# Hand-synchronised fp32 row-dot, scale and shift kernel with a four-slot load, compute and store pipeline

A Trainium2 kernel in raw Bass, reviewed for correctness before it was run.

## The reference

~~~python
import numpy as np
import jax
import jax.numpy as jnp
def _softmax(x, axis=-1):
    return jax.nn.softmax(x, axis=axis)
def _gelu(x):
    return jax.nn.gelu(x, approximate=True)
def _silu(x):
    return jax.nn.silu(x)
def _sigmoid(x):
    return jax.nn.sigmoid(x)
def _layernorm(x, axis=-1, eps=1e-5):
    m = jnp.mean(x, axis=axis, keepdims=True)
    v = jnp.var(x, axis=axis, keepdims=True)
    return (x - m) / jnp.sqrt(v + eps)
def _scatter_add(tgt, idx, src, axis=0):
    return tgt.at[idx].add(src)
def _segment_sum(src, seg, n):
    return jax.ops.segment_sum(src, seg, n)
kernel_name = 'mk_rec_standalone_d1_rec_27464e'
def setup_inputs(seed: int = 0):
    np.random.seed(seed)
    _w = jnp.asarray
    def _rec_inputs():
        import jax
        import jax.numpy as jnp
        _rk = jax.random.key(seed)
        r_initial = -0.000125008 + 0.999885 * jax.random.normal(jax.random.fold_in(_rk, 1), (16384, 2048), jnp.float32)
        r_X = -1.52775e-05 + 0.999936 * jax.random.normal(jax.random.fold_in(_rk, 2), (16384, 2048), jnp.float32)
        return r_initial, r_X
    r_initial, r_X = _rec_inputs()
    def _L0_rec_setup():
        import jax, jax.numpy as jnp
        import numpy as np
        B, D = (16384, 2048)
        key = jax.random.key(seed)
        k1, k2, k3 = jax.random.split(key, 3)
        stdv = 1.0 / np.sqrt(D)
        initial = jax.random.normal(k1, (B, D), dtype=jnp.float32)
        X = jax.random.normal(k2, (B, D), dtype=jnp.float32)
        alphas = jax.random.uniform(k3, (D, 1), dtype=jnp.float32, minval=-stdv, maxval=stdv)
        bias = jnp.zeros((D,), dtype=jnp.float32)
        return {'initial': initial, 'X': X, 'alphas': alphas, 'bias': bias}
    _L0_rec_all = _L0_rec_setup()
    _L0_rec_in = {k: v for k, v in _L0_rec_all.items() if k in ('alphas', 'bias', )}
    del _L0_rec_all
    return {
        "r_initial": r_initial,
        "r_X": r_X,
        "L0_rec_alphas": _L0_rec_in["alphas"],
        "L0_rec_bias": _L0_rec_in["bias"],
    }
def reference(r_initial, r_X, L0_rec_alphas, L0_rec_bias):
    import jax
    import jax.numpy as jnp
    def _L0_rec_ref(initial, X, alphas, bias):
        import jax, jax.numpy as jnp
        import numpy as np
        B, D = (16384, 2048)
        scale = X @ alphas
        return initial * scale + X + bias
    y = _L0_rec_ref(r_initial, r_X, L0_rec_alphas, L0_rec_bias)
    return y
_drawn_inputs = setup_inputs
def setup_inputs(seed=0):
    import zlib
    import numpy as np
    out = dict(_drawn_inputs(seed))
    spreads = {'L0_rec_bias': (0.0, 0.1)}
    factors = {}
    for name, (base, spread) in spreads.items():
        noise = np.random.default_rng([zlib.crc32(name.encode()), seed]).standard_normal(out[name].shape)
        drawn = base * np.exp(spread * noise) if base else spread * noise
        out[name] = jnp.asarray(drawn.astype(out[name].dtype))
    for name, factor in factors.items():
        out[name] = (out[name] * factor).astype(out[name].dtype)
    return out
~~~

## The kernel

A first version; none has passed the check yet.

The kernel computes `initial * (X @ alphas) + X + bias` in fp32 over 64 tiles of 256 rows, with per-engine programs and explicit semaphores. TensorE broadcasts alphas and bias to all 128 partitions of PSUM once, using a one-row matmul against ones. For each row block, VectorE takes the dot product with an accumulator output, adds the bias to X in place, and mixes in `initial` with one `scalar_tensor_tensor`. SP loads and ACT stores run through four slots, so transfers overlap with compute.

~~~python
from contextlib import ExitStack
import concourse.bass as bass
from concourse import mybir
from concourse.alu_op_type import AluOpType as ALU
F32 = mybir.dt.float32
PARTITIONS = 128
ROWS = 2
SLOTS = 4
BANK = 512
DMA_DONE = 16
def rec_scale_program(nc, initial, X, alphas, bias, out):
    B, D = X.shape
    TILE_ROWS = PARTITIONS * ROWS
    TILES = B // TILE_ROWS
    BANKS = D // BANK
    assert B % TILE_ROWS == 0 and D % BANK == 0 and TILES % SLOTS == 0 and 2 * BANKS <= 8
    PASSES = TILES // SLOTS
    with ExitStack() as ctx:
        def sbuf(name, shape):
            return ctx.enter_context(nc.sbuf_tensor(name, shape, F32))
        def sem(name):
            return ctx.enter_context(nc.semaphore(name))
        x_tiles = sbuf("x_tiles", [PARTITIONS, SLOTS, ROWS, D])
        init_tiles = sbuf("init_tiles", [PARTITIONS, SLOTS, ROWS, D])
        products = sbuf("products", [PARTITIONS, D])
        scales = sbuf("scales", [PARTITIONS, SLOTS, ROWS])
        ones = sbuf("ones", [1, PARTITIONS])
        alphas_row = sbuf("alphas_row", [1, D])
        bias_row = sbuf("bias_row", [1, D])
        alphas_all = ctx.enter_context(nc.psum_tensor("alphas_all", [PARTITIONS, D], F32))
        bias_all = ctx.enter_context(nc.psum_tensor("bias_all", [PARTITIONS, D], F32))
        alphas_loaded, bias_loaded = sem("alphas_loaded"), sem("bias_loaded")
        ones_ready = sem("ones_ready")
        alphas_spread, bias_spread = sem("alphas_spread"), sem("bias_spread")
        x_loaded = [sem(f"x_loaded{s}") for s in range(SLOTS)]
        init_loaded = [sem(f"init_loaded{s}") for s in range(SLOTS)]
        stored = [sem(f"stored{s}") for s in range(SLOTS)]
        dots_done = sem("dots_done")
        shifts_done = sem("shifts_done")
        mixes_done = sem("mixes_done")
        def x_dram(row0):
            return X[bass.ds(row0, TILE_ROWS), :].rearrange("(p r) d -> p r d", p=PARTITIONS)
        def init_dram(row0):
            return initial[bass.ds(row0, TILE_ROWS), :].rearrange("(p r) d -> p r d", p=PARTITIONS)
        def out_dram(row0):
            return out[bass.ds(row0, TILE_ROWS), :].rearrange("(p r) d -> p r d", p=PARTITIONS)
        block = ctx.enter_context(nc.Block())
        @block.sync
        def _(sp):
            sp.dma_start(alphas_row[:], alphas.rearrange("d a -> a d")).then_inc(alphas_loaded, DMA_DONE)
            sp.dma_start(bias_row[:], bias.rearrange("(a d) -> a d", a=1)).then_inc(bias_loaded, DMA_DONE)
            for s in range(SLOTS):
                sp.dma_start(x_tiles[:, s], x_dram(s * TILE_ROWS)).then_inc(x_loaded[s], DMA_DONE)
                sp.dma_start(init_tiles[:, s], init_dram(s * TILE_ROWS)).then_inc(init_loaded[s], DMA_DONE)
            with sp.Fori(1, PASSES) as n:
                for s in range(SLOTS):
                    row0 = n * (SLOTS * TILE_ROWS) + s * TILE_ROWS
                    sp.wait_ge(mixes_done, n * (SLOTS * ROWS) + (s + 1 - SLOTS) * ROWS)
                    sp.dma_start(x_tiles[:, s], x_dram(row0)).then_inc(x_loaded[s], DMA_DONE)
                    sp.wait_ge(stored[s], n * DMA_DONE)
                    sp.dma_start(init_tiles[:, s], init_dram(row0)).then_inc(init_loaded[s], DMA_DONE)
        @block.tensor
        def _(pe):
            pe.wait_ge(ones_ready, 1)
            pe.wait_ge(alphas_loaded, DMA_DONE)
            for b in range(BANKS):
                cols = slice(b * BANK, (b + 1) * BANK)
                nc.tensor.matmul(alphas_all[:, cols], ones[:], alphas_row[:, cols],
                                 start=True, stop=True).then_inc(alphas_spread, 1)
            pe.wait_ge(bias_loaded, DMA_DONE)
            for b in range(BANKS):
                cols = slice(b * BANK, (b + 1) * BANK)
                nc.tensor.matmul(bias_all[:, cols], ones[:], bias_row[:, cols],
                                 start=True, stop=True).then_inc(bias_spread, 1)
        @block.vector
        def _(dve):
            nc.vector.memset(ones[:], 1.0).then_inc(ones_ready, 1)
            dve.wait_ge(alphas_spread, BANKS)
            dve.wait_ge(bias_spread, BANKS)
            with dve.Fori(0, PASSES) as n:
                for s in range(SLOTS):
                    dve.wait_ge(x_loaded[s], n * DMA_DONE + DMA_DONE)
                    for r in range(ROWS):
                        done = n * (SLOTS * ROWS) + (s * ROWS + r)
                        nc.vector.tensor_tensor_reduce(
                            out=products[:], in0=x_tiles[:, s, r], in1=alphas_all[:], scale=1.0,
                            scalar=0.0, op0=ALU.mult, op1=ALU.add,
                            accum_out=scales[:, s, r:r + 1]).then_inc(dots_done, 1)
                        nc.vector.tensor_tensor(x_tiles[:, s, r], x_tiles[:, s, r], bias_all[:],
                                                ALU.add).then_inc(shifts_done, 1)
                        if r == 0:
                            dve.wait_ge(init_loaded[s], n * DMA_DONE + DMA_DONE)
                        dve.wait_ge(dots_done, done + 1)
                        dve.wait_ge(shifts_done, done + 1)
                        nc.vector.scalar_tensor_tensor(
                            out=init_tiles[:, s, r], in0=init_tiles[:, s, r],
                            scalar=scales[:, s, r:r + 1], in1=x_tiles[:, s, r],
                            op0=ALU.mult, op1=ALU.add).then_inc(mixes_done, 1)
        @block.scalar
        def _(act):
            with act.Fori(0, PASSES) as n:
                for s in range(SLOTS):
                    act.wait_ge(mixes_done, n * (SLOTS * ROWS) + (s + 1) * ROWS)
                    act.dma_start(out_dram(n * (SLOTS * TILE_ROWS) + s * TILE_ROWS),
                                  init_tiles[:, s]).then_inc(stored[s], DMA_DONE)
            for s in range(SLOTS):
                act.wait_ge(stored[s], PASSES * DMA_DONE)
_INS = ['r_initial', 'r_X', 'L0_rec_alphas', 'L0_rec_bias']
_OUTS = [((16384, 2048), 'float32')]
def kernel(**inputs):
    import numpy as _np
    import concourse.bacc as _bacc
    from concourse import mybir as _mybir
    from concourse.bass_utils import run_bass_kernel_spmd as _run
    nc = _bacc.Bacc("TRN2", target_bir_lowering=False, num_devices=1)
    arrays, args = {}, []
    for name in _INS:
        a = _np.ascontiguousarray(inputs[name])
        arrays[f"in_{name}_dram"] = a
        args.append(nc.dram_tensor(f"in_{name}_dram", a.shape, _mybir.dt.from_np(a.dtype), kind="ExternalInput").ap())
    for i, (shape, dtype) in enumerate(_OUTS):
        dt = _mybir.dt.from_np(_np.dtype(dtype))
        args.append(nc.dram_tensor(f"out_{i}_dram", shape, dt, kind="ExternalOutput").ap())
    rec_scale_program(nc, *args)
    r = _run(nc, [arrays], core_ids=[0])
    got = tuple(r.results[0][f"out_{i}_dram"] for i in range(len(_OUTS)))
    return got[0]
~~~

## The check

The check is the build for the chip, then a run in the instruction-level simulator with its race detector on. The run must end, and the outputs must be finite and agree with the reference within bounds. The ways it can end:

A. it passes
B. a data race: two accesses to the same memory (SBUF, PSUM or DRAM) that nothing orders, a PSUM bank conflict among them
C. a semaphore race: a wait that different increments can meet, or an increment or clear that is not ordered with a wait and can change what the wait sees
D. deadlock or hang: instructions wait on each other for ever, whether the build finds the cycle, the simulator stops, or the run times out
E. NaN or inf turns up in an output or on the way
F. wrong values: finite, but they differ from the reference by more than the check allows
G. a read of memory that was never written or still holds another tile's data, or an access out of bounds
H. the build refuses the kernel: no space, an operand or instruction that the hardware rules do not allow, or a check of the builder such as low-precision accumulation
I. the chip stops the program with an error

## The review, before the run

With B=16384 and D=2048 the constants are TILES=64, PASSES=16 and BANKS=4.

**x_tiles (SP writes, VectorE reads and rewrites).** The reload of slot s in pass n waits for `mixes_done` at `n * (SLOTS * ROWS) + (s + 1 - SLOTS) * ROWS`. For n=1, s=0 this is 8-6=2, exactly the two mixes of slot 0 in pass 0. For s=3 it is 8. Each mix follows waits on its own dot and shift, so every access to the old tile has ended. VectorE reads the new tile after `x_loaded[s]` reaches 16n+16, and only one load per slot is in flight. Safe.

**init_tiles (SP writes, VectorE rewrites, ACT stores).** ACT waits for `n * (SLOTS * ROWS) + (s + 1) * ROWS`, both mixes of the slot. SP waits for `stored[s]` at 16n before reloading, meaning all n earlier stores have landed. VectorE waits for `init_loaded[s]` at r == 0, which covers both rows. Safe.

**VectorE against itself.** The mix reads `scales` from the dot and x from the shift. Both read-after-write pairs are closed by `dve.wait_ge(dots_done, done + 1)` and `dve.wait_ge(shifts_done, done + 1)`. The Trainium skill's VectorE page says same-engine program order alone does not make a read-after-write safe. `products` is rewritten by the next dot, but that dot issues after the wait on the previous one.

The place that deserves least trust is the shift. It writes `x_tiles[:, s, r]` directly after the dot that reads the same 8 KiB per partition, with no wait between them. This is a write-after-read on one in-order queue. The shift starts after the dot's stream, and each shift element is written only after it is read, so stale data cannot reach the dot. A detector that orders same-engine instructions only through completion semaphores would still report it.

**Semaphore counts.** `dots_done`, `shifts_done` and `mixes_done` each end at 16·8=128. Each `x_loaded`, `init_loaded` and `stored` ends at 256: one prologue load plus 15 loop loads, or 16 stores. ACT's last wait is `PASSES * DMA_DONE` = 256, so the program does not end before its stores.

Every DMA semaphore has a single transfer outstanding. The next load in a slot is issued only after VectorE has consumed the previous one, and the next store needs the next load, which waited on the previous store. No wait can be met by a partial mix of increments.

**Deadlock.** SP for pass n needs only mixes and stores of pass n-1. VectorE needs loads already issued, and ACT needs mixes. The startup chain is memset, matmuls, loop. There is no cycle.

**PSUM.** Two [128, 2048] fp32 tensors take 4+4 banks, the full eight. Each matmul writes 512 fp32 columns, one bank, with `start=True`. VectorE waits for four increments on each spread semaphore before its first read, and PE never writes again, so there is no bank conflict. Each VectorE instruction has at most one PSUM tensor input.

**Space.** x and init take 64 KiB each, products and the two rows 8 KiB each, plus `ones` and `scales`: about 152.5 KiB per partition, under the roughly 208 KiB usable.

**Shapes and bounds.** The largest `row0` is 15·1024+3·256=16128, and adding 256 gives 16384. `"(p r) d -> p r d"` is the same for X, initial and out, so rows line up. `"d a -> a d"` on [2048, 1] stays contiguous. All operands start at partition 0.

**Unwritten reads.** `ones`, `scales` and both PSUM tensors are written before use. `products` is never read.

**Numerics.** Everything is fp32. The dot uses X before the in-place bias add, as the reference does. The mix gives `initial * scale + (X + bias)`. Broadcasting through a multiply by 1.0 and a 2048-term fp32 sum should stay within ordinary tolerance.

**Builder.** Register-valued waits, dynamic DRAM row offsets, the per-engine `Fori` and the `tensor_tensor_reduce` argument names cannot be confirmed from the code alone. This is the second doubt, after the write-after-read.

Chances: A 62%, B 16%, C 3%, D 2%, E 1%, F 2%, G 1%, H 12%, I 1%.

Forecast: A

## The result

The version passed the check.

## Why

Only one run is shown and no part was left out of it, so the account below rests on counting in the code. Every slip described is not run.

**Reloading `x_tiles`.** SP overwrites slot s only after `sp.wait_ge(mixes_done, n * (SLOTS * ROWS) + (s + 1 - SLOTS) * ROWS)`. For n=1 the four targets are 2, 4, 6 and 8, the counts at which slots 0 to 3 of pass 0 have both rows mixed. Each mix comes after waits on its dot and its shift, so all readers and writers of the old tile have finished. If the `+ 1` were dropped, the target for n=1, s=0 would be 0. The load could then overwrite a tile that VectorE had not yet consumed.

**Reloading `init_tiles`.** The result is built in place, so the store is the last reader. `sp.wait_ge(stored[s], n * DMA_DONE)` asks for n finished stores before load n. Without it, the `mixes_done` wait would show only that the result exists, not that it has been read out. The new load would race the store.

**DMA counts.** Each slot has its own load and store semaphores, and at most one transfer per semaphore is in flight. SP issues the next x load after the mixes, which waited for the previous load. The next store depends on an init load that waited for the previous store. The Trainium skill's DMA page states that two transfers sharing a semaphore can satisfy a wait with a mix of their partial increments. One `x_loaded` for all slots would create that case, with four loads issued in the prologue.

**Shift to mix on VectorE.** The mix directly follows the shift in the engine's instruction stream and reads the same row. `dve.wait_ge(shifts_done, done + 1)` orders them, and `done` runs from 0 to 127 over 16 passes, matching one increment per row. Without that wait, the mix would read a row whose last writes might not be visible. The scalar from the dot is likewise ordered, by `dve.wait_ge(dots_done, done + 1)`.

**Dot to shift.** The shift overwrites the row the dot reads, and no wait stands between them. They are in program order on one engine. The race detector was on and the run passed, so it did not report this pair. The run does not say by what rule the detector accepted it.

**Values.** The dot comes before the in-place bias add, so `scale` uses plain X, as in `scale = X @ alphas`. With the two swapped, each scale would gain the dot product of bias and alphas. The reference replaces the zero bias with noise of spread 0.1, so that extra term would have a standard deviation near 0.06.

**PSUM.** The two tensors fill eight banks and each matmul writes one. VectorE waits for `BANKS` increments on both spread semaphores, after which TensorE writes nothing. No two engines use a bank together.

**Ending.** ACT waits for `PASSES * DMA_DONE`, which is 256 on each `stored` semaphore, so the last stores are covered.

The evidence does not settle the size of the error, the margin to the bound, or the speed.

## On a chip

The dot-to-shift overwrite has no semaphore between its two instructions, and the stale data that the Trainium skill's VectorE page measures between two instructions with no semaphore is in reads after writes, so it neither condemns nor clears this pair on silicon. The accuracy of the fp32 broadcast through TensorE and the overlap of transfers with compute are also untested on a chip; for these, nothing is shown.

## The review in hindsight

The forecast was right. The deciding step was the count of the `x_tiles` reload wait with real numbers, "For n=1, s=0 this is 8-6=2, exactly the two mixes of slot 0 in pass 0", together with the check that each DMA semaphore has one transfer outstanding.

The review also singled out the one unguarded pair, the shift's overwrite of the row that the dot reads. It rightly treated this as the main risk. The pass shows that the pair was accepted.

One claim there went too far: "stale data cannot reach the dot". It was derived from in-order streaming and was not backed by a measurement of a write after a read. The builder doubts, such as register-valued waits and dynamic row offsets, could not be closed by reading the code, and the run closed them.

## What to carry to other kernels

In a hand-synchronised slot pipeline, name the last reader of each buffer and check that the reload waits on that reader. Here that is the mix for X and the store for `initial`. Put numbers into the wait for the first reload and for the first and last slot, where an offset slip can show as a target that is too low, such as 0. Give DMA transfers that can be in flight at the same time separate semaphores, and guard same-engine reads after writes with a completion wait.
